# A change to a kernel

A Trainium2 kernel in Tile. Each change is traced through the code before it is run; then its result is given, and at the end why.

## The inputs

The reference program's inputs, by name, type and shape:

~~~text
x: float32 [4, 128, 64, 64]
L0_conv_pe: float32 [4096, 128]
L0_conv_norm_g: float32 [128]
L0_conv_norm_b: float32 [128]
L0_conv_conv1_w: float32 [128, 1, 3, 3]
L0_conv_conv1_b: float32 [128]
L0_conv_ca1_w: float32 [32, 128]
L0_conv_ca2_w: float32 [128, 32]
L0_conv_conv2_w: float32 [128, 1, 3, 3]
L0_conv_conv2_b: float32 [128]
L0_conv_head_w: float32 [1, 128]
L0_conv_head_b: float32 [1]
L0_conv_in_proj_w: float32 [512, 128]
L0_conv_conv1d_w: float32 [256, 4]
L0_conv_conv1d_b: float32 [256]
L0_conv_x_proj_w: float32 [40, 256]
L0_conv_dt_proj_w: float32 [256, 8]
L0_conv_dt_proj_b: float32 [256]
L0_conv_A_log: float32 [256, 16]
L0_conv_D: float32 [256]
L0_conv_out_proj_w: float32 [128, 256]
L1_attn_W_in: float32 [128, 512]
L1_attn_W_delta: float32 [256, 256]
L1_attn_W_B: float32 [256, 256]
L1_attn_W_C: float32 [256, 256]
L1_attn_W_out: float32 [256, 128]
L1_attn_A: float32 [256, 256]
L1_attn_D: float32 [256]
L1_ffn_sigma: float32 [16]
L1_ffn_phi: float32 [4096, 16]
L1_ffn_M_u: float32 [4, 3, 128, 128]
L1_ffn_M_phi_plus: float32 [4, 16, 128, 128]
L1_ffn_M_phi_minus: float32 [4, 16, 128, 128]
L1_ffn_log_weights: float32 [4]
L1_ffn_gumbel: float32 [4]
~~~

## The kernel

This version passes the check below. Parts that the changes do not touch are left out, as marked.

~~~python
from contextlib import ExitStack
import concourse.bass as bass
import concourse.tile as tile
from concourse import mybir
from concourse.masks import make_identity
from concourse._compat import with_exitstack
F32 = mybir.dt.float32
AF = mybir.ActivationFunctionType
ALU = mybir.AluOpType
PSUM = bass.MemoryType.PSUM
DRAM = bass.MemoryType.DRAM
AX = mybir.AxisListType.X
NB = 4
L = 4096
PT = 4
@with_exitstack
def layer0_front(ctx: ExitStack, tc, ident, half, w, x, xnt, permd, pqd, mud):
    nc = tc.nc
    cp = ctx.enter_context(tc.tile_pool(name="a_c", bufs=1))
    xp = ctx.enter_context(tc.tile_pool(name="a_x", bufs=1))
    sm = ctx.enter_context(tc.tile_pool(name="a_sm", bufs=2))
    pm = ctx.enter_context(tc.tile_pool(name="a_pm", bufs=6, space=PSUM))
    ps1 = ctx.enter_context(tc.tile_pool(name="a_p1", bufs=2, space=PSUM))
    def load(name, shape, src):
        t = cp.tile(shape, F32, name=name)
        nc.sync.dma_start(t, src)
        return t
    def column(name, src):
        return load(name, [src.shape[0], 1], src.unsqueeze(1))
# ... lines 30 to 37 left out
    d1 = cp.tile([128, PT, 128], F32, name="d1")
    d2 = cp.tile([128, PT, 128], F32, name="d2")
# ... lines 40 to 42 left out
    group = cp.tile([128, 32, 4], F32, name="group")
    nc.vector.memset(group, 0.25)
    nc.gpsimd.affine_select(
        out=group, in_=group, compare_op=ALU.is_ge, fill=0.0, base=0,
        pattern=[[-4, 32], [0, 4]], channel_multiplier=1,
    )
    nc.gpsimd.affine_select(
        out=group, in_=group, compare_op=ALU.is_ge, fill=0.0, base=3,
        pattern=[[4, 32], [0, 4]], channel_multiplier=-1,
    )
    ones = cp.tile([128, 128], F32, name="ones")
    nc.vector.memset(ones, 1.0)
    before = cp.tile([128, 2, 256], F32, name="before")
    nc.vector.memset(before, 1.0)
    nc.gpsimd.affine_select(
        out=before, in_=before, compare_op=ALU.is_gt, fill=0.0, base=0,
        pattern=[[128, 2], [-1, 256]], channel_multiplier=1,
    )
    index = cp.tile([128, 256], F32, name="index")
    nc.gpsimd.iota(
        index, pattern=[[1, 256]], base=0, channel_multiplier=0, allow_small_or_imprecise_dtypes=True
    )
    def bordered(name):
        t = xp.tile([128, 66, 66], F32, tag=name, name=name)
        nc.vector.memset(t[:, 0, :], 0.0)
        nc.vector.memset(t[:, 65, :], 0.0)
        nc.vector.memset(t[:, 1:65, 0:1], 0.0)
        nc.vector.memset(t[:, 1:65, 65:66], 0.0)
        return t, t[:, 1:65, 1:65]
    def conv(img, diag, taps, h, oy):
        ps = pm.tile([128, 8, 64], F32, tag="mm", name="conv")
        sum_ = sm.tile([128, 8, 64], F32, tag="conv", name="sum", bufs=3)
        for tap in range(9):
# ... lines 76 to 78 left out
            if tap < PT:
                nc.tensor.matmul(ps, diag[:, tap, :], rows, start=tap == 0, stop=tap == PT - 1)
            else:
                nc.vector.scalar_tensor_tensor(
                    sum_, rows, taps[:, tap : tap + 1], ps if tap == PT else sum_, ALU.mult, ALU.add
                )
        return sum_
    def by_patch(t, oy):
        return t.rearrange("c (py px oy ox) -> c oy py px ox", px=16, oy=4, ox=4)[:, oy]
# ... lines 88 to 90 left out
    def tokens(b):
        xs = xp.tile([128, 3 + L], F32, tag="xs", name="xs")[:, 0:L]
        nc.sync.dma_start(xs, x[b])
        yield
        st = sm.tile([128, 8, 6], F32, tag="st", name="st")
        for q in range(8):
            nc.vector.bn_stats(st[:, q, :], xs[:, bass.ts(q, 512)])
        mv = sm.tile([128, 2], F32, tag="mv", name="mv")
        nc.vector.bn_aggr(mv, st)
        yield
        gm = sm.tile([128, 1], F32, tag="gm", name="gm")
        sq = sm.tile([128, 1], F32, tag="sq", name="sq")
        same_group = group.rearrange("p a b -> p (a b)")
        gs = ps1.tile([128, 1], F32, tag="one", name="gs")
# ... lines 105 to 108 left out
        gs = ps1.tile([128, 1], F32, tag="one", name="gs")
        nc.tensor.matmul(gs, same_group, sq, start=True, stop=True)
        nc.vector.tensor_scalar(sq, gs, 1e-5, None, ALU.add)
        rs = sm.tile([128, 1], F32, tag="rs", name="rs")
        nc.gpsimd.tensor_tensor(rs, sq, half[:, 0:1], ALU.pow)
        yield
        xg, inside = bordered("xg")
# ... lines 116 to 118 left out
        xp1 = xp.tile([128, L], F32, tag="xp1", name="xp1")
# ... lines 120 to 124 left out
        x1 = xp.tile([128, 2, 16, 128], F32, tag="x1", name="x1", bufs=2)
        stx = sm.tile([128, 2, 16, 6], F32, tag="stx", name="stx")
        st1 = sm.tile([128, 2, 16, 6], F32, tag="st1", name="st1")
        mvx = sm.tile([128, 2, 16, 2], F32, tag="mvx", name="mvx")
        mv1 = sm.tile([128, 2, 16, 2], F32, tag="mv1", name="mv1")
        patches = xp1.rearrange("c (h p o) -> c h o p", h=2, o=16)
        for h in range(2):
            for oy in range(4):
                tp = pm.tile([128, 4, 128], F32, tag="mm", name="tp")
# ... lines 134 to 144 left out
        r1 = sm.tile([128, 2, 16], F32, tag="r1", name="r1")
        ve = sm.tile([128, 2, 16], F32, tag="ve", name="ve")
        nc.vector.tensor_scalar(ve, mv1[:, :, :, 1], 1e-5, None, ALU.add)
        nc.gpsimd.tensor_tensor(
            r1.rearrange("p h o -> p (h o)"), ve.rearrange("p h o -> p (h o)"), half[:, :32], ALU.pow
        )
        m1 = sm.tile([128, 2, 16], F32, tag="m1", name="m1")
        nc.vector.scalar_tensor_tensor(m1, mv1[:, :, :, 0], -1.0, r1, ALU.mult, ALU.mult)
        return xg, x1, mvx, r1, m1
    def ordered(b, xg, x1, mvx, r1, m1):
        f1, inside1 = bordered("f1")
        sums = sm.tile([128, 8], F32, tag="sums", name="sums")
# ... lines 157 to 170 left out
        mean = sm.tile([128, 1], F32, tag="mean", name="mean")
        nc.vector.tensor_reduce(mean, sums, AX, ALU.add)
        nc.vector.tensor_scalar(mean, mean, 1.0 / L, None, ALU.mult)
        hid = ps1.tile([32, 1], F32, tag="one", name="hid")
        nc.tensor.matmul(hid, ca1, mean, start=True, stop=True)
        hs = sm.tile([32, 1], F32, tag="hs", name="hs")
        nc.vector.tensor_scalar(hs, hid, 0.0, None, ALU.max)
        cap = ps1.tile([128, 1], F32, tag="one", name="cap")
        nc.tensor.matmul(cap, ca2, hs, start=True, stop=True)
        ca = sm.tile([128, 1], F32, tag="ca", name="ca")
        nc.scalar.activation(ca, cap, AF.Sigmoid)
        yield
        d2b = xp.tile([128, PT, 128], F32, tag="d2b", name="d2b")
        nc.vector.tensor_scalar(d2b, d2, ca, None, ALU.mult)
        w2b = sm.tile([128, 9], F32, tag="w2b", name="w2b")
        nc.vector.tensor_scalar(w2b, w2, ca, None, ALU.mult)
        yield
        f2 = xp.tile([128, L], F32, tag="f2", name="f2")
# ... lines 189 to 195 left out
        sc = ps1.tile([128, 2, 16], F32, tag="one", name="sc")
# ... lines 197 to 205 left out
        s1 = sm.tile([128, 2, 16], F32, tag="s1", name="s1")
        nc.scalar.activation(s1, sc, AF.Sigmoid, bias=head_b)
        s2 = sm.tile([128, 2, 16], F32, tag="s2", name="s2")
# ... lines 209 to 211 left out
        score = sm.tile([128, 2], F32, tag="score", name="score")
# ... lines 213 to 215 left out
        row = ps1.tile([128, 2, 128], F32, tag="one", name="row")
        for h in range(2):
            dg = sm.tile([128, 128], F32, tag="dg", name="dg")
            nc.vector.tensor_scalar(dg, ident, score[:, h : h + 1], None, ALU.mult)
            nc.tensor.matmul(row[:, h, :], ones, dg, start=True, stop=True)
        scores = sm.tile([128, 256], F32, tag="scores", name="scores")
        nc.vector.tensor_copy(scores, row.rearrange("p h j -> p (h j)"))
        perm = sm.tile([128, 2, 256], F32, tag="perm", name="perm")
        for h in range(2):
            more = sm.tile([128, 1], F32, tag="more", name="more")
            same = sm.tile([128, 1], F32, tag="same", name="same")
            junk = sm.tile([128, 256], F32, tag="junk", name="junk")
            mine = score[:, h : h + 1]
            nc.vector.tensor_scalar(junk, scores, mine, None, ALU.is_gt, ALU.add, accum_out=more)
            junk = sm.tile([128, 256], F32, tag="junk", name="junk")
# ... lines 231 to 236 left out
        for h in range(2):
            tp = ps1.tile([128, 2, 128], F32, tag="one", name="tp1")
            for k in range(2):
                nc.tensor.transpose(tp[:, k, :], perm[:, k, bass.ts(h, 128)], ident)
            pt = sm.tile([128, 256], F32, tag="pt", name="pt")
# ... lines 242 to 244 left out
        xn = xp.tile([128, 3 + L], F32, tag="xs", name="xn")
        nc.vector.memset(xn[:, 0:3], 0.0)
        ranked = xn[:, 3:].rearrange("c (r o) -> c o r", o=16)
        for o in range(0, 16, 2):
            ps = pm.tile([128, 2, 256], F32, tag="mm", name="ranked")
# ... lines 250 to 257 left out
    class Pieces:
        def __init__(self, pieces):
            self.pieces, self.result = pieces, None
        def go(self, n=1000):
            for _ in range(n):
                try:
                    next(self.pieces)
                except StopIteration as e:
                    self.result = self.result or e.value
                    return
    first = Pieces(tokens(0))
    first.go()
    for b in range(NB):
        rest = Pieces(ordered(b, *first.result))
        first = Pieces(tokens(b + 1)) if b + 1 < NB else Pieces(iter(()))
        first.go(1)
        for _ in range(4):
# ... lines 275 to 288 left out
NS = 16
SUB = 256
PJ = 512
@with_exitstack
def layer0_scan(ctx: ExitStack, tc, ident, w, x, xnt, permd, x2, omd, psum, following):
    nc = tc.nc
    ctx.enter_context(tc.manual_schedule())
    cp = ctx.enter_context(tc.tile_pool(name="b_c", bufs=1))
    big = ctx.enter_context(tc.tile_pool(name="b_big", bufs=2))
    sm = ctx.enter_context(tc.tile_pool(name="b_sm", bufs=1))
    wk = ctx.enter_context(tc.tile_pool(name="b_wk", bufs=3))
    dr = ctx.enter_context(tc.tile_pool(name="b_dr", bufs=2, space=DRAM))
    pa = ctx.enter_context(tc.tile_pool(name="b_pa", bufs=1, space=PSUM))
    ps_ = ctx.enter_context(tc.tile_pool(name="b_ps", bufs=1, space=PSUM))
    def load(name, shape, src):
        t = cp.tile(shape, F32, name=name)
        nc.sync.dma_start(t, src)
        return t
    def halves(name, src):
        return load(name, [128, 2], src.rearrange("(k p) -> p k", p=128))
# ... lines 309 to 318 left out
    diag = cp.tile([128, 2, 128], F32, name="diag")
    for k in range(2):
        nc.vector.tensor_scalar(diag[:, k, :], ident, dd[:, k : k + 1], None, ALU.mult)
    an = load("an", [128, 2, NS], w["A_log"].rearrange("(k p) n -> p k n", p=128))
    nc.scalar.activation(an, an, AF.Exp)
    nc.vector.tensor_scalar(an, an, -1.0, None, ALU.mult)
    ow = load("ow", [128, 2, 128], w["out_proj_w"].rearrange("(k p) c -> p k c", p=128))
    last = cp.tile([128, NS, 2], F32, name="last")
    factors = [pa.tile([128, 2, 2, SUB], F32, name=f"f{i}") for i in range(2)]
    for da in factors:
        nc.vector.memset(da[:, :, :, 0:1], 0.0)
    states = pa.tile([128, 2, 2, SUB], F32, name="states")
    def middle():
        return ps_.tile([128, 512], F32, tag="mm", name="mm")
    psum.append(middle)
    def project(b, unit, into):
        xz, dt, dx, af, bcd = into
        xin = big.tile([128, 3 + PJ], F32, tag="xin", name="xin")
        nc.sync.dma_start(xin, xnt[b][:, bass.ds(PJ * unit, 3 + PJ)])
        yield "free"
        yield "free"
        for k in range(2):
            yield "mm"
            ps = middle()
            for i in range(4):
                nc.tensor.matmul(
                    ps, taps[:, i, bass.ts(k, 128)], xin[:, bass.ds(i, PJ)], start=i == 0, stop=i == 3
                )
            yield "hold"
            yield "post"
            nc.scalar.activation(xz[:, k, :], ps, AF.Identity, bias=cb[:, k : k + 1])
        for k in range(2):
            yield "mm"
            ps = middle()
            nc.tensor.matmul(ps, win[:, bass.ts(2 + k, 128)], xin[:, 3:], start=True, stop=True)
            yield "post"
            nc.scalar.copy(xz[:, 2 + k, :], ps)
        yield "free"
        nc.scalar.activation(xz, xz, AF.Silu)
        yield "mm"
        ps = middle()
        for k in range(2):
            nc.tensor.matmul(ps[:96], xw[:, k, :], xz[:, k, :], start=k == 0, stop=k == 1)
        yield "post"
        bc = big.tile([96, PJ], F32, tag="bc", name="bc")
        nc.scalar.copy(bc, ps[:96])
        nc.sync.dma_start(bcd[0], bc[32 : 32 + NS, :])
        nc.sync.dma_start(bcd[1], bc[64 : 64 + NS, :])
        for k in range(2):
            yield "mm"
            ps = middle()
            nc.tensor.matmul(ps, dw[:, bass.ts(k, 128)], bc[0:8, :], start=True, stop=True)
            yield "post"
            nc.scalar.activation(dt[:, k, :], ps, AF.Identity, bias=db[:, k : k + 1])
        yield "free"
        nc.scalar.activation(dt, dt, AF.Softplus)
        yield "free"
        nc.gpsimd.tensor_tensor(dx, dt, xz[:, 0:2, :], ALU.mult)
        yield "free"
        yield "free"
        for i in range(PJ // SUB):
            for k in range(2):
                nc.scalar.activation(
                    af[:, i, :, k], an[:, k, :], AF.Exp, scale=dt[:, k, SUB * i : SUB * i + 1]
                )
    def output(b, unit, yg):
        yield "mm"
        ps = middle()
        for i in range(PJ // 128):
            for k in range(2):
                nc.tensor.matmul(
                    ps[:, bass.ts(i, 128)], yg[:, k, bass.ts(i, 128)], ow[:, k, :], start=k == 0, stop=k == 1
                )
        yield "post"
        ot = sm.tile([128, PJ // 128, 128], F32, tag="ot", name="ot", bufs=2)
        nc.scalar.copy(ot, ps.rearrange("p (i c) -> p i c", c=128))
        rows = omd[b].rearrange("h r o c -> (h r o) c")[bass.ts(unit, PJ)]
        nc.sync.dma_start(rows.rearrange("(i p) c -> p i c", p=128), ot)
    def put_back(b):
        def image(t, h, oy):
            return t[b].rearrange("c (y oy x) -> c y oy x", oy=4, x=64)[:, bass.ts(h, 8), oy, :]
        def load(i):
            h, oy = divmod(i, 4)
            xs = sm.tile([128, 8, 64], F32, tag="xs", name="xs", bufs=2)
            nc.sync.dma_start(xs, image(x, h, oy))
            om = sm.tile([128, 2, 4, 128], F32, tag="om", name="om", bufs=2)
            for r in range(2):
                nc.sync.dma_start(om[:, r], omd[b, r][:, bass.ts(oy, 4)])
            return xs, om
        for _ in range(3):
            yield "free"
        ahead = load(0)
        for i in range(8):
            h, oy = divmod(i, 4)
            (xs, om), ahead = ahead, load(i + 1) if i < 7 else None
            yield "free"
            yield "mm"
            ps = middle()
            for ox in range(4):
                for r in range(2):
                    nc.tensor.matmul(
                        ps[:, bass.ts(ox, 128)], om[:, r, ox, :], perm_t[:, b, r, bass.ts(h, 128)],
                        start=r == 0, stop=r == 1,
                    )
            yield "post"
            dst = xs.rearrange("c py (px ox) -> c py px ox", ox=4)
            nc.vector.tensor_tensor(
                dst, dst, ps.rearrange("c (ox py px) -> c py px ox", ox=4, px=16), ALU.add
            )
            nc.sync.dma_start(image(x2, h, oy), xs)
    units = [(b, unit) for b in range(NB) for unit in range(L // PJ)]
    pairs = NS // 2
    per = PJ // SUB * pairs
    steps = per * len(units)
    def place(j):
        return j // per, j % per // pairs, j % pairs
    def tiles():
        return (
            big.tile([128, 4, PJ], F32, tag="xz", name="xz", bufs=3),
            big.tile([128, 2, PJ], F32, tag="dt", name="dt", bufs=3),
            big.tile([128, 2, PJ], F32, tag="dx", name="dx", bufs=3),
            big.tile([128, PJ // SUB, NS, 2], F32, tag="af", name="af"),
            dr.tile([2, NS, PJ], F32, tag="bcd", name="bcd"),
        )
    def fetch(j):
        n, i, g = place(j)
        bc = wk.tile([128, 2, 2, SUB], F32, tag="bc", name="bcb", bufs=8)
        src = ready[n][4][:, 2 * g : 2 * g + 2, bass.ts(i, SUB)]
        for q in range(2):
            nc.sync.dma_start(bc[:, q], src[q].partition_broadcast(128))
        return bc
    def carry(j):
        n, i, g = place(j)
        if units[n][1] or i:
            cols = bass.ds(2 * g, NS // 2)
            af = ready[n][3]
            nc.gpsimd.tensor_tensor(af[:, i, cols, :], af[:, i, cols, :], last[:, cols, :], ALU.mult)
    def spread(j, bc):
        n, i, g = place(j)
        v = wk.tile([128, 2, 2, SUB], F32, tag="v", name="v", bufs=6)
        nc.gpsimd.tensor_tensor(
            v, ready[n][2][:, :, bass.ts(i, SUB)].unsqueeze(1).broadcast_to((128, 2, 2, SUB)),
            bc[:, 0].unsqueeze(2).broadcast_to((128, 2, 2, SUB)), ALU.mult,
        )
        if units[n][1] or i:
            nc.gpsimd.tensor_tensor(
                v[:, :, :, 0], v[:, :, :, 0], ready[n][3][:, i, 2 * g : 2 * g + 2, :], ALU.add
            )
        return v
    def lift(j):
        n, i, g = place(j)
        for a in range(2):
            for k in range(2):
                nc.scalar.activation(
                    factors[j % 2][:, a, k, 1:], ready[n][1][:, k, SUB * i + 1 : SUB * i + SUB], AF.Exp,
                    scale=an[:, k, 2 * g + a : 2 * g + a + 1],
                )
    def shared(j):
        n, i, g = place(j)
        return g in ((1, 3, 5), (1, 4))[i]
    def scan(j, v):
        n, i, g = place(j)
        flat = "p n k t -> p (n k t)"
        h = v if shared(j) else states
        nc.vector.tensor_tensor_scan(
            h.rearrange(flat), factors[j % 2].rearrange(flat), v.rearrange(flat), 0.0, ALU.mult, ALU.add
        )
        return h
    def keep(j, h):
        n, i, g = place(j)
        nc.vector.tensor_copy(last[:, 2 * g : 2 * g + 2, :], h[:, :, :, SUB - 1])
    def product(j, h, bc):
        mine = shared(j)
        p = wk.tile([128, 2, 2, SUB], F32, tag="pp" if mine else "p", name="p", bufs=2 if mine else 3)
        engine = nc.gpsimd if mine else nc.vector
        engine.tensor_tensor(p, h, bc[:, 1].unsqueeze(2).broadcast_to((128, 2, 2, SUB)), ALU.mult)
        return p
    y = {}
    def add_up(j, p):
        n, i, g = place(j)
        if g == 0:
            y[n, i] = ps_.tile([128, 2, SUB], F32, tag="y", name="y")
        t = y[n, i]
        for a in range(2):
            nc.tensor.matmul(
                t.rearrange("p k t -> p (k t)"), ident, p[:, a].rearrange("p k t -> p (k t)"),
                start=g == 0 and a == 0, stop=False, skip_group_check=True,
            )
        if g == pairs - 1:
            for k in range(2):
                nc.tensor.matmul(
                    t[:, k, :], diag[:, k, :], ready[n][0][:, k, bass.ts(i, SUB)], start=False, stop=True,
                    skip_group_check=True,
                )
    def gated(j):
        n, i, g = place(j)
        if i == 0:
            ygs[n] = big.tile([128, 2, PJ], F32, tag="yg", name="yg")
        cols = bass.ts(i, SUB)
        nc.vector.tensor_tensor(ygs[n][:, :, cols], y.pop((n, i)), ready[n][0][:, 2:4, cols], ALU.mult)
        if i == PJ // SUB - 1:
            b, unit = units[n]
            behind.append(output(b, unit, ygs.pop(n)))
            if unit == L // PJ - 1 and b < NB - 1:
                behind.append(put_back(b))
    class Work:
        def __init__(self, pieces):
            self.pieces = pieces
            self.next()
        def next(self):
            self.kind = next(self.pieces, None)
    ready, ygs, behind = {0: tiles()}, {}, []
    for _ in project(*units[0], ready[0]):
        pass
    fronts, extra, rear, holder = [], [], None, None
    ahead = [1]
    def beside(j):
        nonlocal rear, holder
        if holder:
            keep = holder.kind == "hold"
            holder.next()
            holder = holder if keep else None
        if ahead[0] < len(units) and j >= per * (ahead[0] - 1) - 9:
            ready[ahead[0]] = tiles()
            fronts.append(Work(project(*units[ahead[0]], ready[ahead[0]])))
            ahead[0] += 1
        if j == steps - 64:
            extra.append(Work(following))
        while fronts and fronts[0].kind is None:
            fronts.pop(0)
        if (rear is None or rear.kind is None) and behind:
            rear = Work(behind.pop(0))
        for work in (*fronts, rear, *extra):
            if work and work.kind == "free":
                work.next()
        for work in (*fronts, rear, *extra):
            if work and work.kind == "mm" and holder is None:
                work.next()
                holder = work
    bcs, vs, prods, states_of = {}, {}, {}, {}
    for j in range(-9, steps):
        if 0 <= j + 5 < steps:
            bcs[j + 5] = fetch(j + 5)
        if 0 <= j + 3 < steps:
            if (j + 3) % (pairs // 2) == 0:
                carry(j + 3)
            vs[j + 3] = spread(j + 3, bcs[j + 3])
        if 0 <= j + 1 < steps:
            lift(j + 1)
        if j < 0:
            beside(j)
            continue
        if j and shared(j - 1):
            prods[j - 1] = product(j - 1, states_of.pop(j - 1), bcs.pop(j - 1))
        h = scan(j, vs.pop(j))
        if j >= 2 and (j - 2) % pairs == pairs - 1:
            gated(j - 2)
        if shared(j):
            states_of[j] = h
        else:
            prods[j] = product(j, h, bcs.pop(j))
        keep(j, h)
        if j >= 3 and shared(j - 3):
            add_up(j - 3, prods.pop(j - 3))
        if j and not shared(j - 1):
            add_up(j - 1, prods.pop(j - 1))
        beside(j)
    add_up(steps - 1, prods.pop(steps - 1))
    gated(steps - 1)
    while holder or extra[0].kind or rear and rear.kind or behind:
        beside(steps)
TS = 512
NCH = L // TS
NT = TS // 128
GD = 8
VD = 4
NQ = 5
NK = 16
def spectral_weights(ctx, tc, sigma, m_u, m_plus, m_minus, log_w, gumbel, pqd, mud):
    nc = tc.nc
    cp = ctx.enter_context(tc.tile_pool(name="w_c", bufs=1))
    mp = ctx.enter_context(tc.tile_pool(name="w_m", bufs=2))
    lw = cp.tile([128, 4], F32, name="lw")
    gb = cp.tile([128, 4], F32, name="gb")
    nc.sync.dma_start(lw, log_w.partition_broadcast(128))
    nc.sync.dma_start(gb, gumbel.partition_broadcast(128))
    sig = cp.tile([128, NK], F32, name="sig")
    nc.sync.dma_start(sig, sigma.partition_broadcast(128))
    nc.vector.tensor_tensor(lw, lw, gb, ALU.add)
    top = cp.tile([128, 1], F32, name="top")
    nc.vector.tensor_reduce(top, lw, AX, ALU.max)
    nc.vector.tensor_scalar(lw, lw, top, None, ALU.subtract)
    soft = cp.tile([128, 4], F32, name="soft")
    tot = cp.tile([128, 1], F32, name="tot")
# ... lines 613 to 617 left out
    hard = cp.tile([128, 4], F32, name="hard")
    nc.vector.tensor_scalar(hard, soft, top, None, ALU.is_equal)
    seen = cp.tile([128, 1], F32, name="seen")
    free = cp.tile([128, 1], F32, name="free")
    nc.vector.tensor_copy(seen, hard[:, 0:1])
    for i in range(1, 4):
        nc.vector.tensor_scalar(free, seen, -1.0, 1.0, ALU.mult, ALU.add)
        nc.vector.tensor_tensor(hard[:, i : i + 1], hard[:, i : i + 1], free, ALU.mult)
        nc.vector.tensor_tensor(seen, seen, hard[:, i : i + 1], ALU.max)
    wt = cp.tile([128, 4], F32, name="wt")
    nc.vector.tensor_tensor(wt, hard, soft, ALU.subtract)
    nc.vector.tensor_tensor(wt, wt, soft, ALU.add)
    quarter = cp.tile([128, NK], F32, name="quarter")
    nc.vector.memset(quarter, 0.25)
    nc.gpsimd.tensor_tensor(sig, sig, quarter, ALU.pow)
    both = cp.tile([128, 4, NK], F32, name="both")
    for i in range(4):
        nc.vector.tensor_scalar(both[:, i, :], sig, wt[:, i : i + 1], None, ALU.mult)
    def branch_sums(dst, src, weight):
        for i in range(4):
            nc.scalar.activation(dst(3 - i), src(i), AF.Copy, scale=weight(i))
        for i in range(1, 4):
            nc.gpsimd.tensor_tensor(dst(3 - i), dst(3 - i), dst(4 - i), ALU.add)
    for k in range(3):
        raw = mp.tile([128, 2, 4, 128], F32, tag="raw", name="mu")[:, 0]
        nc.sync.dma_start(raw, m_u[:, k].rearrange("i d e -> d i e"))
        sums = mp.tile([128, 2, 4, 128], F32, tag="sums", name="mue")[:, 0]
        branch_sums(lambda r: sums[:, r], lambda i: raw[:, i], lambda i: wt[:, i : i + 1])
        nc.sync.dma_start(mud[:, :, k], sums)
    def fetch(k):
        raw = mp.tile([128, 2, 4, 128], F32, tag="raw", name="raw")
        nc.sync.dma_start(raw[:, 0], m_plus[:, k].rearrange("i d e -> d i e"))
        nc.sync.dma_start(raw[:, 1], m_minus[:, k].rearrange("i d e -> d i e"))
        return raw
    ahead = fetch(0)
    yield
    for k in range(NK):
        raw, ahead = ahead, fetch(k + 1) if k + 1 < NK else None
        sums = mp.tile([128, 2, 4, 128], F32, tag="sums", name="sums")
        branch_sums(lambda r: sums[:, :, r], lambda i: raw[:, :, i], lambda i: both[:, i, k : k + 1])
        pq = mp.tile([128, 2, 4, 128], F32, tag="pq", name="pq")
        nc.gpsimd.tensor_tensor(pq[:, 0], sums[:, 0], sums[:, 1], ALU.add)
        nc.gpsimd.tensor_tensor(pq[:, 1], sums[:, 0], sums[:, 1], ALU.subtract)
        for side in range(2):
            nc.sync.dma_start(pqd[k, side], pq[:, side])
        yield
def layer1_weights(nc, pool, w_in, w_delta, w_b, w_c, w_out, a_t):
    win = pool.tile([128, 512], F32, name="win")
    nc.sync.dma_start(win, w_in)
    wbd = pool.tile([128, 2, 512], F32, name="wbd")
    for t, s in ((wbd[:, :, 0:256], w_b), (wbd[:, :, 256:512], w_delta)):
        nc.sync.dma_start(t, s.rearrange("(k p) n -> p k n", p=128))
    wo = pool.tile([128, 2, 128], F32, name="wo")
    nc.sync.dma_start(wo, w_out.rearrange("(k p) n -> p k n", p=128))
    at = pool.tile([128, 2, 256], F32, name="at")
    nc.sync.dma_start(at, a_t.rearrange("(k p) d -> p k d", p=128))
    return win, wbd, w_c.rearrange("(k p) n -> p k n", p=128), wo, at
def projection(ctx, tc, ident, half, weights, x2, psum, second):
    nc = tc.nc
    first = ctx.enter_context(tc.tile_pool(name="p_1", bufs=1))
    sm = ctx.enter_context(tc.tile_pool(name="p_sm", bufs=2))
    dr = ctx.enter_context(tc.tile_pool(name="p_dr", bufs=2, space=DRAM))
    win, wbd, wc, wo, at = weights
    eps = first.tile([128, 1], F32, name="eps")
    nc.vector.memset(eps, 1e-5)
    def small():
        return sm.tile([128, 2 + TS], F32, tag="t2", name="t2", bufs=3)[:, 0:TS]
    def wide():
        return sm.tile([128, 2, TS], F32, tag="t4", name="t4", bufs=1)
    def middle():
        return psum[0]()
    def normalise(t):
        st = sm.tile([128, NT, 6], F32, tag="st", name="st")
        mv = sm.tile([128, NT, 2], F32, tag="mv", name="mv")
        for i in range(NT):
            nc.vector.bn_stats(st[:, i, :], t[:, i, :])
        for i in range(NT):
            nc.vector.bn_aggr(mv[:, i, :], st[:, i, :])
        yield "free"
        ve = sm.tile([128, NT], F32, tag="ve", name="ve")
        nc.scalar.activation(ve, mv[:, :, 1], AF.Identity, bias=eps)
        ms = sm.tile([128, NT], F32, tag="ms", name="ms")
        nc.scalar.activation(ms, mv[:, :, 0], AF.Copy, scale=-1.0)
        yield "free"
        rs = sm.tile([128, NT], F32, tag="rs", name="rs")
        nc.gpsimd.tensor_tensor(rs, ve, half[:, :NT], ALU.pow)
        nc.gpsimd.tensor_tensor(ms, ms, rs, ALU.mult)
        for _ in range(5):
            yield "free"
        for i in range(NT):
            nc.scalar.activation(
                t[:, i, :], t[:, i, :], AF.Identity, bias=ms[:, i : i + 1], scale=rs[:, i : i + 1]
            )
    def set_of(pool):
        return [pool.tile(shape, F32, name=name) for name, shape in (
            ("u", [128, 2, TS]), ("c", [128, 2, TS]), ("vf", [128, 2, 256]),
        )]
    af = first.tile([128, 2, 256], F32, name="af")
    sets = [set_of(first)]
    def tiles(n):
        if n and len(sets) < 2:
            sets.append(set_of(second[0]))
        u, c, vf = sets[n % 2]
        gate = dr.tile([128, 2, TS], F32, tag="gate", name="gate")
        delta = dr.tile([256, TS], F32, tag="delta", name="delta")
        return u, c, gate, delta, af, vf
    def project(b, ch, into):
        u, c, gate, delta, af, vf = into
        xq = small()
        nc.sync.dma_start(xq, x2[b][:, bass.ts(ch, TS)])
# ... lines 728 to 733 left out
        nc.scalar.copy(tr, tp)
        yield "free"
        tr = tr.rearrange("p (i c) -> p i c", i=NT)
        yield from normalise(tr)
# ... lines 738 to 745 left out
        for j in range(2):
# ... lines 747 to 750 left out
            nc.scalar.copy(z[:, j, :], ps)
        yield "free"
        nc.scalar.activation(z, z, AF.Silu)
        nc.sync.dma_start(gate, z)
# ... lines 755 to 770 left out
        for j in range(2):
# ... lines 772 to 793 left out
            for h in range(2):
                nc.vector.tensor_tensor(af[:, h, bass.ts(j, 128)], ps[:, 0:128], at[:, h, bass.ts(j, 128)], ALU.mult)
        yield "free"
        nc.scalar.activation(af, af, AF.Exp)
    return sm, small, wide, middle, normalise, tiles, project
@with_exitstack
def layer1(ctx: ExitStack, tc, ident, weights, work, psum, second, phi, pqd, mud, x, omd, permd, first, x2, x3, out):
    nc = tc.nc
    ctx.enter_context(tc.manual_schedule())
    wp = ctx.enter_context(tc.tile_pool(name="s_w", bufs=1))
    big = ctx.enter_context(tc.tile_pool(name="s_big", bufs=1))
    wk = ctx.enter_context(tc.tile_pool(name="s_wk", bufs=2))
    sp = ctx.enter_context(tc.tile_pool(name="s_sp", bufs=3))
    dr = ctx.enter_context(tc.tile_pool(name="s_dr", bufs=2, space=DRAM))
    pa = ctx.enter_context(tc.tile_pool(name="s_pa", bufs=1, space=PSUM))
    pm = ctx.enter_context(tc.tile_pool(name="s_pm", bufs=1, space=PSUM))
    pc = ctx.enter_context(tc.tile_pool(name="s_pc", bufs=2, space=PSUM))
    pf = ctx.enter_context(tc.tile_pool(name="s_pf", bufs=1, space=PSUM))
    sm, small, wide, middle, normalise, tiles, project = work
    psum[0] = lambda: pm.tile([128, TS], F32, tag="mm", name="mm")
    second.append(big)
    wo, at = weights[3:]
    flip = wp.tile([128, 128], F32, name="flip")
    nc.vector.memset(flip, 0.0)
    nc.gpsimd.affine_select(
        out=flip, in_=flip, compare_op=ALU.not_equal, fill=1.0, base=-127, pattern=[[1, 128]],
        channel_multiplier=1,
    )
    halos = [wp.tile([128, 2], F32, name=f"halo{i}") for i in range(2)]
    lasts = [wp.tile([128, 2, 256], F32, name=f"last{i}") for i in range(2)]
    factors = [pa.tile([128, 2, TS], F32, name=f"da{i}") for i in range(2)]
    for da in factors:
        nc.vector.memset(da[:, :, 0:1], 0.0)
    def put_back():
        b = NB - 1
        image = lambda t, h, oy: t[b].rearrange("c (y oy x) -> c y oy x", oy=4, x=64)[:, bass.ts(h, 8), oy, :]
        for h in range(2):
            for oy in range(4):
                om = wide().rearrange("p r (i c) -> p r i c", i=4)
                for r in range(2):
                    nc.sync.dma_start(om[:, r], omd[b, r][:, bass.ts(oy, 4)])
                perm = small()[:, 0:256].rearrange("p (r j) -> p r j", r=2)
                nc.sync.dma_start(perm, permd[:, b, :, bass.ts(h, 128)])
                xs = small().rearrange("c (py x) -> c py x", x=64)
                nc.sync.dma_start(xs, image(x, h, oy))
                yield "mm"
                ps = middle()
                for ox in range(4):
                    for r in range(2):
                        nc.tensor.matmul(
                            ps[:, bass.ts(ox, 128)], om[:, r, ox, :], perm[:, r, :], start=r == 0, stop=r == 1
                        )
                yield "post"
                dst = xs.rearrange("c py (px ox) -> c py px ox", ox=4)
                nc.vector.tensor_tensor(
                    dst, dst, ps.rearrange("c (ox py px) -> c py px ox", ox=4, px=16), ALU.add
                )
                nc.sync.dma_start(image(x2, h, oy), xs)
    tokens = {}
    def output(b, ch, yt, gate):
# ... lines 854 to 879 left out
        nc.scalar.copy(tk, tp)
        yield "free"
        yield from normalise(tk.rearrange("p (i c) -> p i c", i=NT))
        yield "mm"
        if ch % 2 == 0:
            tokens[b, ch // 2] = sp.tile([128, 2, 4, 128], F32, tag="tok", name="tok", bufs=6)
# ... lines 886 to 897 left out
        ut = sm.tile([128, 2 + TS], F32, tag="t2", name="ut", bufs=3)
        nc.scalar.copy(ut[:, 2:].rearrange("p (a q) -> p q a", q=2), up.rearrange("p (q a) -> p q a", q=2))
        if ch:
            nc.scalar.copy(ut[:, 0:2], halos[b % 2])
        else:
            nc.scalar.activation(ut[:, 0:2], ident[:, 0:2], AF.Copy, scale=0.0)
        nc.scalar.copy(halos[b % 2], ut[:, TS:])
# ... lines 905 to 922 left out
    partial = dr.tile([2, 4, 2, 128, TS], F32, name="partial", bufs=1)
    def block(b, blk):
        if b < NB - 2:
            tasks = [(b, blk, range(blk + 1), False, True)]
        else:
            tasks = (
                [(b, 0, [0], False, True), (b, 2, [0], False, False), (b, 3, [0], False, False)],
                [(b, 1, [0, 1], False, True), (b, 2, [1], True, False), (b, 3, [1], True, False)],
                [(b, 2, [2], True, True), (b, 3, [2], True, False)],
                [(b, 3, [3], True, True)],
            )[blk]
        add([(b, blk, [(src, range(4)) for src in srcs], *rest) for b, blk, srcs, *rest in tasks])
    def add(tasks):
        for task in tasks:
            queue.extend(
                (task, r, k, side, n)
                for r in range(2) for k in range(NK) for side in range(2) for n in range(len(task[2]))
            )
    def load(i):
        (b, blk, sources, _, _), r, k, side, which = queue[i]
        src = sources[which][0]
        if which == 0:
            segs = (0, 2) if blk == 0 else (min(blk + 1, 3), 1)
            pq = sp.tile([128, 2, 128], F32, tag="pq", name="pq", bufs=4)
            nc.sync.dma_start(pq[:, 0 : segs[1]], pqd[k, side][:, bass.ds(*segs)])
            mats[i] = pq
        lo = max(0, 512 * (blk - src) - 384)
        width = 896 if src < blk else 512
        strip = sp.tile([128, 896], F32, tag="strip", name="strip")
        start = (NK + k) * row + r if side else k * row + 1
        nc.sync.dma_start(strip[:, :width], bass.AP(phi.tensor, start + lo, [[1, 128], [1, width]]))
        strips[i] = strip, lo
    def products():
        issued = i = 0
        waiting = None
        fin = None
        xo = sofar = None
        def finish(item):
            nonlocal fin, xo, sofar
            (b, blk, sources, partly, full), r, k, side, pq, u = item
            first = 128 * sources[0][1][0] if sources[0][0] == blk else 0
            for job in [j for j in later if j[1] is u]:
                later.remove(job)
                job[2]()
            begin, end = (k, side) == (0, 0), (k, side) == (NK - 1, 1)
            cost = TS - first
            if begin:
# ... lines 970 to 972 left out
                fin = pf.tile([128, TS], F32, tag="fin", name="fin")
                if full and r == 0:
                    xo = sp.tile([128, 2 * TS], F32, tag="xo", name="xo", bufs=1)
                    nc.sync.dma_start(xo, x3[b][:, bass.ts(blk, 2 * TS)])
            for n, (c0, w) in enumerate([(0, 256), (256, 256)] if blk == 0 else [(first, TS - first)]):
                nc.tensor.matmul(
                    fin[:, bass.ds(c0, w)], pq[:, n, :], u[:, bass.ds(c0, w)],
                    start=begin and n == 0, stop=end and not partly, skip_group_check=True,
                )
            if partly and (k, side) == (NK - 1, 0):
                sofar = sp.tile([128, TS], F32, tag="conved", name="sofar")
                nc.sync.dma_start(sofar, partial[b % 2, blk, r])
            if end and partly:
                nc.tensor.matmul(fin, ident, sofar, start=False, stop=True, skip_group_check=True)
                cost += TS
            if end:
                f, o = fin, xo
                def add():
                    if full:
                        dst = o.rearrange("p (a q) -> p q a", q=2)[:, r, :]
                        nc.vector.tensor_tensor(dst, dst, f, ALU.add)
                        if r:
                            nc.sync.dma_start(out[b][:, bass.ts(blk, 2 * TS)], o)
                    else:
                        t = sp.tile([128, TS], F32, tag="conved", name="sum")
                        nc.scalar.copy(t, f)
                        nc.sync.dma_start(partial[b % 2, blk, r], t)
                later.append((now[0] + 3, "sum", add))
            return cost
        while True:
            if i >= len(queue):
                if waiting and now[0] >= waiting[1] + 3:
                    item, waiting = waiting[0], None
                    yield finish(item)
                else:
                    yield 0
                if i < len(queue):
                    start = now[0] + 5
                    while now[0] < start:
                        while issued < min(len(queue), i + 3):
                            load(issued)
                            issued += 1
                        yield 0
                continue
            while issued < len(queue) and issued < i + 3:
                load(issued)
                issued += 1
            task, r, k, side, which = queue[i]
            b, blk, sources = task[:3]
            src, js = sources[which]
            final = which == len(sources) - 1
            if which == 0:
                pq = mats.pop(i)
                ps = pc.tile([128, TS], F32, tag="conv", name="conv")
            strip, lo = strips.pop(i)
            tok = tokens[b, src]
            for j in js:
                skip = 128 * j if src == blk else 0
                c0 = 512 * (blk - src) - 128 * j + skip
                nc.tensor.matmul(
                    ps[:, skip:], tok[:, 1 - r if side else r, j, :], strip[:, bass.ds(c0 - lo, TS - skip)],
                    start=which == 0 and j == js[0], stop=final and j == js[-1],
                )
                if j < js[-1]:
                    yield TS - skip
            i += 1
            if final:
                u = sp.tile([128, TS], F32, tag="conved", name="conved")
                cols = bass.ds(first := 128 * js[0] if src == blk else 0, TS - first)
                def empty(u=u, ps=ps, cols=cols):
                    nc.scalar.copy(u[:, cols], ps[:, cols])
                later.append((now[0] + 1, u, empty))
                before, waiting = waiting, ((task, r, k, side, pq, u), now[0] + 1)
                yield TS - skip
                if before:
                    yield finish(before[0])
            else:
                yield TS - skip
    def fetch(d, ready):
        dl = wk.tile([128, VD, TS], F32, tag="dlb", name="dlb", bufs=3)
        nc.sync.dma_start(dl, ready[3][bass.ds(d, VD), :].partition_broadcast(128))
        return dl
    def carry(b, ch, d, ready):
        af, vf = ready[4:]
        last = lasts[b % 2]
        cols = bass.ds(d, 128)
        if ch:
            nc.gpsimd.tensor_tensor(af[:, :, cols], af[:, :, cols], last[:, :, cols], ALU.mult)
            nc.gpsimd.tensor_tensor(vf[:, :, cols], vf[:, :, cols], af[:, :, cols], ALU.add)
    def spread(q, d, dl, ready):
        nc.gpsimd.tensor_tensor(
            ring[:, q % NQ, :, :, 1:], ready[0][:, :, 1:].unsqueeze(1).broadcast_to((128, VD, 2, TS - 1)),
            dl[:, :, 1:].unsqueeze(2).broadcast_to((128, VD, 2, TS - 1)), ALU.mult,
        )
    def begin(q, d, ready):
        nc.scalar.copy(
            ring[:, q % NQ, :, :, 0], ready[5][:, :, bass.ds(d, VD)].rearrange("p h d -> p d h")
        )
    def lift(d, da, dl):
        for h in range(2):
            nc.scalar.activation(da[:, h, 1:], dl[:, d % VD, 1:], AF.Exp, scale=at[:, h, d : d + 1])
    def scan(k, da):
        v = ring[:, k // VD % NQ, k % VD].rearrange("p h t -> p (h t)")
        nc.vector.tensor_tensor_scan(v, da.rearrange("p h t -> p (h t)"), v, 0.0, ALU.mult, ALU.add)
    def group(q):
        first, second = (q % NQ, (q + 1) % NQ)
        ap = ring[:, first]
        steps = [list(x) for x in ap.ap]
        size = VD * 2 * TS
        def moving(h, t0, n):
            return bass.AP(
                ap.tensor, ap.offset + h * TS + t0,
                [steps[0], [(second - first) * size, 2], [2 * TS, VD], [1, n]],
            )
        return moving
    def contract(q, c, g, last):
        yd = dr.tile([130, NT, 32, GD], F32, tag="yd", name="yd", bufs=12)
        yp = {}
        moving = group(q)
        def products(i):
            if i % 2 == 0:
                yp[i // 2] = pm.tile([128, 2, GD, 32], F32, tag="mm", name="yp")
            for h in range(2):
                for p in range(4):
                    t = bass.ds(128 * i + 32 * p, 32)
                    nc.tensor.matmul(
                        yp[i // 2][bass.ts(p, 32), i % 2], c[:, h, t], moving(h, 128 * i + 32 * p, 32),
                        start=h == 0, stop=h == 1,
                    )
        def put(j):
            ye = wk.tile([128, 2, 32, GD], F32, tag="ye", name="ye")
            nc.scalar.copy(ye, yp[j].rearrange("p i d t -> p i t d"))
            nc.sync.dma_start(yd[0:128, 2 * j : 2 * j + 2], ye)
        def carried():
            if last is not None:
                for n in range(GD // VD):
                    nc.scalar.copy(
                        last[:, :, bass.ds(g * GD + n * VD, VD)].rearrange("p h d -> p d h"),
                        ring[:, (q + n) % NQ, :, :, TS - 1],
                    )
        def take(yt):
            flat = yd.rearrange("p i t d -> (p i t d)")
            for q in range(4):
                rows = flat[bass.ds(32 * q * NT * 32 * GD, 32 * (NT * 32 + 1) * GD)]
                rows = rows.rearrange("(r x) -> r x", r=32)[:, 0 : NT * 32 * GD].rearrange(
                    "r (i y) -> r i y", i=NT
                )[:, :, 0:GD]
                nc.sync.dma_start(yt[bass.ts(q, 32), :, bass.ts(g, GD)], rows)
# ... lines 1121 to 1124 left out
    def due():
        for job in [j for j in later if j[0] <= now[0]]:
            later.remove(job)
            job[2]()
    parts = [(b, ch) for b in range(NB - 2) for ch in range(NCH)]
    parts += [(b, ch) for ch in range(NCH) for b in (NB - 2, NB - 1)]
    ready = {0: first}
    dls = {}
    ring = wk.tile([128, NQ, VD, 2, TS], F32, name="ring", bufs=1)
    steps = 256 * len(parts)
    pieces = []
    side, kind = None, None
    spectral, credit = products(), 0
    def beside(n):
        if n:
            yield from output(*parts[n - 1], done.pop(n - 1), ready.pop(n - 1)[2])
        else:
            yield from put_back()
        if n + 1 < len(parts):
            ready[n + 1] = tiles(n + 1)
            yield from project(*parts[n + 1], ready[n + 1])
    done, takes = {}, []
    def fetch_y(n, d):
        for _ in range(2):
            if takes and takes[0][0] <= n - 1 or d >= 6 * GD and len(takes) > 1:
                m, take = takes.pop(0)
                if m not in done:
                    done[m] = big.tile([128, NT, 256], F32, tag="yt", name="yt", bufs=1)
                take(done[m])
    for k in range(-12, steps):
        now[0] = k
        j = k + 10
        if 0 <= j < steps and j % 128 == 0:
            carry(*parts[j // 256], j % 256, ready[j // 256])
        j = k + 6
        if 0 <= j < steps and j % VD == 0:
            spread(j // VD, j % 256, dls[j // VD], ready[j // 256])
        j = k + 1
        if 0 <= j < steps:
            lift(j % 256, factors[j % 2], dls[j // VD])
        j = k + 10
        if 0 <= j < steps and j % VD == 0:
            dls[j // VD] = fetch(j % 256, ready[j // 256])
        j = k + 2
        if 0 <= j < steps and j % VD == 0:
            begin(j // VD, j % 256, ready[j // 256])
        if k < 0:
            continue
# ... lines 1173 to 1175 left out
        if pieces:
            pieces.pop(0)()
        scan(k, factors[k % 2])
        if d % GD == GD - 1:
            more, take = contract((k - GD + 1) // VD, ready[n][1], d // GD, lasts[b % 2] if ch + 1 < NCH else None)
            pieces += more
            takes.append((n, take))
        if d == GD:
            side = beside(n)
            kind = next(side, None)
        at_step = d % GD
        if kind == "free" or (kind == "mm" and at_step == 6) or (kind == "post" and at_step == 7):
            kind = next(side, None)
        if at_step == GD - 1:
            fetch_y(n, d)
        pace = 1.4 if n < 2 * NCH else 1.7
        credit = min(credit + pace * TS, pace * TS)
        while credit > 0:
            cost = next(spectral)
            if cost == 0:
                break
            credit -= cost
    for piece in pieces:
        piece()
    while takes:
        fetch_y(len(parts), 0)
    idle = 0
    def go_on():
        nonlocal idle
        now[0] += 1
        due()
        idle = 0 if next(spectral) else idle + 1
# ... lines 1208 to 1214 left out
def conv_attn_hybrid(ctx: ExitStack, tc, w, out):
    nc = tc.nc
    const = ctx.enter_context(tc.tile_pool(name="const", bufs=1))
    dram = ctx.enter_context(tc.tile_pool(name="dram", bufs=1, space=DRAM))
    ident = const.tile([128, 128], F32, name="ident")
    make_identity(nc, ident)
    half = const.tile([128, 32], F32, name="half")
    nc.vector.memset(half, -0.5)
    x2 = dram.tile([NB, 128, L], F32, name="x2")
    x3 = dram.tile([NB, 128, L], F32, name="x3")
    x = w["x"]
    xnt = dram.tile([NB, 128, 3 + L], F32, name="xnt")
    pqd = dram.tile([NK, 2, 128, 4, 128], F32, name="pqd")
    mud = dram.tile([128, 4, 3, 128], F32, name="mud")
    permd = dram.tile([128, NB, 2, 256], F32, name="permd")
    omd = dram.tile([NB, 2, 128, 16, 128], F32, name="omd")
    layer0_front(tc, ident, half, w, x, xnt, permd, pqd, mud)
    pool = ctx.enter_context(tc.tile_pool(name="weights", bufs=1))
    weights = layer1_weights(nc, pool, *(w[k] for k in ("W_in", "W_delta", "W_B", "W_C", "W_out", "A")))
    psum, second = [], []
    work = projection(ctx, tc, ident, half, weights, x2, psum, second)
# ... lines 1236 to 1249 left out
    for to, of, n in ((0, 0, 8), (32, 8, NS), (64, 8 + NS, NS)):
# ... lines 1251 to 1260 left out
def kernel(**inputs):
# ... lines 1262 to 1265 left out
    args = {
        k: nc.dram_tensor(f"in_{k}", v.shape, mybir.dt.from_np(v.dtype), kind="ExternalInput").ap()
        for k, v in w.items()
    }
    out = nc.dram_tensor("out", (NB, 128, L), F32, kind="ExternalOutput").ap()
# ... lines 1271 to 1275 left out
~~~

## The check

Each version is built for the chip and then run in the instruction-level simulator with its race detector on. The run must end, and the outputs must be finite and agree with the reference within bounds. A version can fail by a data race, a semaphore race, a deadlock, NaN or inf, wrong values, a read of memory that it has not written, or a refusal by the build. The simulator fills memory that was never written with NaN and refuses most reads of bytes that still belong to an earlier tile. Tile gives a tile its slot at its first write; tiles of one tag take their slots in the order in which the code first writes them, while other ready work may be reordered; a deadlock over slots is found when the kernel is built. The race detector takes semaphore waits and drains, with what follows from them, as order. Queue order serves between TensorE's matmuls and transposes, except in the row-tile case below; on another engine it does not order a compute instruction's write after an earlier compute instruction's read, whatever the distance. It also counts as data races, when nothing orders them, two engines on one PSUM bank and 32-partition quadrant, reads included; two matmuls from different row tiles of one tiling mode into one bank and quadrant; and two Pool instructions in which different Q7 cores both read or both write the same 16 partitions, the cores being counted from each operand's start partition. A wait on an engine's compute instruction covers its earlier compute instructions. Most reads of SBUF or PSUM bytes last written under another tensor's name are refused, padding included.

## Change 1, to the kernel above

~~~diff
--- before.py
+++ after.py
@@ -412,6 +412,7 @@
             h, oy = divmod(i, 4)
             (xs, om), ahead = ahead, load(i + 1) if i < 7 else None
             yield "free"
+            yield "free"
             yield "mm"
             ps = middle()
             for ox in range(4):
@@ -486,7 +487,8 @@
         return h
     def keep(j, h):
         n, i, g = place(j)
-        nc.vector.tensor_copy(last[:, 2 * g : 2 * g + 2, :], h[:, :, :, SUB - 1])
+        engine = nc.gpsimd if shared(j) else nc.vector
+        engine.tensor_copy(last[:, 2 * g : 2 * g + 2, :], h[:, :, :, SUB - 1])
     def product(j, h, bc):
         mine = shared(j)
         p = wk.tile([128, 2, 2, SUB], F32, tag="pp" if mine else "p", name="p", bufs=2 if mine else 3)
@@ -538,7 +540,7 @@
             keep = holder.kind == "hold"
             holder.next()
             holder = holder if keep else None
-        if ahead[0] < len(units) and j >= per * (ahead[0] - 1) - 9:
+        if ahead[0] < len(units) and j >= per * (ahead[0] - 1) - 13:
             ready[ahead[0]] = tiles()
             fronts.append(Work(project(*units[ahead[0]], ready[ahead[0]])))
             ahead[0] += 1
@@ -569,15 +571,17 @@
             beside(j)
             continue
         if j and shared(j - 1):
-            prods[j - 1] = product(j - 1, states_of.pop(j - 1), bcs.pop(j - 1))
+            h = states_of.pop(j - 1)
+            keep(j - 1, h)
+            prods[j - 1] = product(j - 1, h, bcs.pop(j - 1))
         h = scan(j, vs.pop(j))
-        if j >= 2 and (j - 2) % pairs == pairs - 1:
-            gated(j - 2)
         if shared(j):
             states_of[j] = h
         else:
             prods[j] = product(j, h, bcs.pop(j))
-        keep(j, h)
+            keep(j, h)
+        if j >= 2 and (j - 2) % pairs == pairs - 1:
+            gated(j - 2)
         if j >= 3 and shared(j - 3):
             add_up(j - 3, prods.pop(j - 3))
         if j and not shared(j - 1):
~~~

### Trace

1. The hunks, in order.
   - `put_back`: a second `yield "free"` before each `yield "mm"`.
   - `keep`: `nc.gpsimd` copies into `last` for shared steps.
   - `beside`: `tiles()` and `project` start at `per*(ahead[0]-1)-13` instead of `-9`. This touches tags xin, xz, dt, dx, af, bcd, bc and the single PSUM `mm` tile.
   - Main loop: shared `keep(j-1, h)` moves one step later, ahead of `product`. Non-shared `keep` stays after `product`. `gated(j-2)` moves behind `product` and `keep`.

2. Is the `last` write on Pool legal and in time? `v` and `last` are SBUF F32 and start at partition 0, so each Q7 core keeps its own partitions. `carry` for g=0 runs at iteration 8m-3 and reads pairs 0..3. The latest is g=3, step 8m-5, kept at 8m-4. `carry` for g=4 runs at 8m+1, and g=5 (step 8m-3) is kept at 8m-2. All are written earlier in code. The last step has g=7, which is not shared, so no `keep` is dropped.

3. Is `v` held long enough? v(j-1) is last read at iteration j. v(j+5), the first of the 6-slot tag that needs one more slot back, is first written at iteration j+2, after that read. `states` is read by Vector `product` and `keep` before the next `scan`, with dependencies tracked by Tile. This closes.

4. Does moving `gated(j-2)` cross `y`? With j-2 at g=7, `add_up(j-1)` opens the next `y` later in the same iteration, still after `gated`. It closes on `add_up` standing last.

5. Timing of `project`, with j0 the creation iteration. At j0 it passes one free; at j0+1 it takes `mm`. With "hold" for the two conv parts, it takes `middle()` at offsets 1, 3, 5, 6, 7, 8, 9 and releases at 10. Softplus runs at 10, `dx` at 11, `af` at 13. Fronts come before `rear` in `for work in (*fronts, rear, *extra)`, so `rear` can acquire only at offsets 10..15 and 0.

6. Do two-buffer tags survive j0 = 16(n-2)+3? bcd(n) is written at offset 8, iteration 16(n-2)+11; bcd(n-2) is last fetched at 16(n-2)+10. af(n) is written at 16(n-2)+16, and af(n-2) is last read by `spread` at 16(n-2)+12. xz(n) is written at 16(n-2)+6, and xz(n-3) is last read at 16(n-2)+1. Each clears.

7. Does yg (`big`, bufs=2) survive? yg(n) is first written by `gated` at 16n+9 and needs `output(n-2)`'s matmuls in the code before that. `output` can be queued behind `put_back`, so batch 0 is run: n0=7, T=16·8=128. Fronts are created at T+3, T+19, T+35.
   - T+1: output(7) queued and acquires. T+2: it ends; `put_back` becomes `rear`.
   - T+4: load(0), load(1), first free. T+6: kind "mm". The front holds from T+4 until T+13.
   - T+13: chunk 0 acquires. T+14: post, then one free is consumed, leaving the second. T+15: chunk 1. The added free makes the spacing two iterations.
   - T+17: chunk 2. T+19: chunk 3 (offset 0). T+20: the front takes over until T+29.
   - T+29, 31, 33, 35: chunks 4 to 7. T+36: the last post runs, the generator ends, and `rear = Work(behind.pop(0))` gives output(8), kind "mm".
   - At T+36 the front created at T+35 also becomes "mm" and is taken first. It holds until T+45, where output(8) at last issues its matmuls.

8. When is yg(10) first written? Step 16·10+7=167, `gated` at 169 = T+41. The two slots then hold yg(8) and yg(9). yg(8) is read by output(8) only at T+45 = 173. The Vector write at 169 thus waits for TensorE matmuls placed later, behind `add_up` matmuls that need Vector products coming after that same write. This is a cycle.

9. Does the same count agree with the passing constants? Fronts at T+7, T+23; one free gives chunk spacing 1. Chunks 0..2 run at T+5..T+7, chunks 3..7 at T+17..T+21, and output(8) at T+22, well before T+41. The count fits the passing version.

10. Could anything rescue it? `extra` begins only at steps-64=448. The left-out lines of `output` belong to the layer 1 function; this `output` is printed whole. `tc.manual_schedule()` is active, and its exact behaviour is not described, but if it keeps each engine's instructions in the written order, Vector's and TensorE's dependencies form the cycle.

11. Weighing: the Pool `keep`, the moved `gated`, and the bcd and af timing all close. The yg slot cycle at iteration 169 does not depend on run-time timing, since the interleaving is fixed in Python. The forecast is a slot deadlock, found when the kernel is built.

Verdict before the run: it deadlocks (chance of passing: 5 in 100).

### Result

The version deadlocked.

~~~text
DeadlockException: Deadlock detected!
Tile yg_6603 (needed by I-6604, InstTensorTensor from kernel.py::520) is waiting for a slot of tag 'yg' (without tag= or offset=, a tile's tag is its name) of pool 'b_big' (bufs=2); all of that tag's slots are held by yg_5857, yg_6235.
Tile y_6605 (needed by I-6606, InstMatmult from kernel.py::505) is waiting for a slot of tag 'y' (without tag= or offset=, a tile's tag is its name) of pool 'b_ps' (bufs=1); all of that tag's slots are held by y_6427.
If the tiles on a line above must be live at the same time, raise bufs= for their tag or give some of them another tag.
  line 1275, in kernel: with tile.TileContext(nc) as tc:
~~~

## Trying a fix

Steps 7 and 8 found this. yg_6603 is yg(10), whose first write I-6604 (line 520) waits while yg_5857 and yg_6235 are yg(8) and yg(9). y_6605, for I-6606, waits on y_6427, which I-6604 reads. The second free in `put_back` sets it off, beside the earlier fronts.

~~~diff
--- before.py
+++ after.py
@@ -412,5 +412,4 @@
             h, oy = divmod(i, 4)
             (xs, om), ahead = ahead, load(i + 1) if i < 7 else None
-            yield "free"
             yield "free"
             yield "mm"
~~~

With one free, chunks 0 to 6 take T+13 to T+19, the front holds until T+29, and chunk 7 goes there. output(8) issues at T+30 and output(9) at T+31, before yg(10) at T+41. No space is added. The Pool `keep`, the moved `gated` and the -13 start remain. The risk is left-out code, so passing is likely. Chance of passing: 88 in 100.

The patched version passed the check.

The run confirms that one free breaks the slot cycle with the Pool `keep`, the moved `gated` and `-13` in place; the patched version was not run on a chip. The patch cures the fault. It gives up the second free before each chunk's matmuls. "output(9) at T+31" is false: `gated` queues it at iteration 161, T+33, where it issues.

## Why change 1 failed

By the check, a tile gets its slot at its first write. That write waits for the readers of the tile that held the slot; here they are matmuls placed later on TensorE, behind an `add_up` that itself waits for this write. So `output(n-2)` must issue before `gated` first writes `yg` for unit n. Before the change, one free and `-9` gave T+22 against T+41. Recounted but not run, `-9` with two frees gives T+38: this cycle takes both edits.

On a chip. The build stops while the instructions are being ordered, so no program exists and nothing reaches a chip.

The trace in hindsight. The forecast was right. Step 7 decided it: T+36 for `rear` and T+45 for the matmuls recount, as does T+41 in step 8. Step 8 leaves out that the first stuck `add_up` waits for the `y` slot, its product for step 168 having been made before the blocked `gated`. Step 9's T+22 recounts too. The deadlock settles step 10's doubt about a rescue. The patched version passed with the Pool `keep` of step 2 in place, though no run tested it alone.

To carry over. When yields or start offsets change in generators that share one PSUM holder and one queue, count the iteration at which each queued consumer finally issues, and compare it with the first write that needs its slot back. Do the count where a long job such as `put_back` stands ahead in the queue.
